# Transformer block with RoPE attention and top-2 mixture of experts

A Trainium2 kernel in raw Bass, and a series of changes to it. Each change is traced through the code, then its result is given.

The kernel runs four batches of 1024 tokens through attention and a mixture of eight experts, with the attention of batch 0 ahead of a hardware loop and that of batches 1 to 3 inside it. Inside the loop, the attention of batch b shares the engines with the expert layers of batch b - 1. SP issues the loads, the scratch copies and the stores; PE runs the matmuls into the PSUM tensors `S`, `OP`, `A` and `BB`; ACT, Pool and the Vector engine do the elementwise work. The query and key parts are staged in `parts`, which shares its memory with `nf`, and the output is built up in `acc`. Orders between engines come from semaphores that count upwards over all batches, with most thresholds computed from the batch number.

## The inputs

The reference program's inputs, by name, type and shape:

~~~text
L0_attn_x: float32 [4, 1024, 256]
L0_attn_Wq: float32 [256, 256]
L0_attn_bq: float32 [256]
L0_attn_Wk: float32 [256, 256]
L0_attn_bk: float32 [256]
L0_attn_Wv: float32 [256, 256]
L0_attn_bv: float32 [256]
L0_attn_Wo: float32 [256, 256]
L0_attn_bo: float32 [256]
L0_ffn_norm_weight: float32 [256]
L0_ffn_gate_weight: bfloat16 [8, 256]
L0_ffn_gate_bias: bfloat16 [8]
L0_ffn_mlp1_weight: bfloat16 [8, 512, 256]
L0_ffn_mlp1_bias: bfloat16 [8, 512]
L0_ffn_mlp2_weight: bfloat16 [8, 256, 256]
L0_ffn_mlp2_bias: bfloat16 [8, 256]
~~~

## The kernel

This version passes the check below. Parts that the changes do not touch are left out, as marked.

~~~python
from contextlib import ExitStack
import concourse.bass as bass
from concourse import mybir
FP32 = mybir.dt.float32
FP32R = mybir.dt.float32r
BF16 = mybir.dt.bfloat16
INT32 = mybir.dt.int32
ALU = mybir.AluOpType
ACT = mybir.ActivationFunctionType
AX_X = mybir.AxisListType.X
P = 128
B, L, E = 4, 1024, 256
H, HD = 16, 16
NE, TOPK, FI = 8, 2, 256
LIMIT, ALPHA, EPS = 7.0, 1.702, 1e-5
CT = E // P
TT = L // P
HG = 4
NG = H // HG
KT = L // P
STEPS = NG * KT
NCH = L // 512
SROWS = 6 * HD
MROWS = 2
VW = HD + 1
SCALE = HD ** -0.5
SAFE_SCORE = 60.0
Q_PARTS = (0, 0, 0, 1, 1, 2)
K_PARTS = (0, 1, 2, 0, 1, 0)
def block_kernel(nc, x, wqk, bqk, wv, bv, wo, nw, gate, gate_b, w1, b1, w2, b2, rope, ident_in, heads_in, rank_in,
                 out, safe_score=SAFE_SCORE):
    ctx = ExitStack()
    with ctx:
        def sb(name, shape, dt):
            return ctx.enter_context(nc.sbuf_tensor(name, shape, dt))
        def ps(name, shape, dt):
            return ctx.enter_context(nc.psum_tensor(name, shape, dt))
        def sem(name):
            return ctx.enter_context(nc.semaphore(name))
        def scratch(name, shape, dt):
            return nc.dram_tensor(name, shape, dt, kind="Internal").ap()
        qk_scr = scratch("qk_scr", (B, 2, 3, E, L), BF16)
        m_scr = scratch("m_scr", (B, MROWS, H, L), BF16)
        sum_scr = scratch("sum_scr", (B * NG, HG, L), FP32)
# ... lines 45 to 64 left out
        X = sb("X", [P, TT, E], FP32)
        X1 = sb("X1", [P, TT, E], FP32)
        xnT = sb("xnT", [P, CT, L], FP32)
        V = sb("V", [P, KT, H, VW], FP32)
# ... lines 69 to 71 left out
        O = sb("O", [P, NG, L], FP32)
# ... lines 73 to 94 left out
        scr16 = ffn[:, :].bitcast(BF16)
        parts = [scr16[:, i * 3 * L:(i + 1) * 3 * L].rearrange("p (a t) -> p a t", a=3) for i in (0, 1)]
        sq = scr16[:, 6 * L:7 * L]
        nf = scr16[:, 0:2 * L].rearrange("p (t c) -> p t c", c=E)
# ... lines 99 to 119 left out
        pick = sb("pick", [P, TT, NE], FP32)
        pickm = sb("pickm", [P, TT], FP32)
        oh1 = sb("oh1", [P, TT, NE], FP32)
        oh2 = sb("oh2", [P, TT, NE], FP32)
        lg2 = sb("lg2", [P, TT, NE], FP32)
        dtop = sb("dtop", [P, TT], FP32)
        etop = sb("etop", [P, TT], FP32)
        w_1 = sb("w_1", [P, TT], FP32)
        w_2 = sb("w_2", [P, TT], FP32)
        comb = sb("comb", [P, TT, NE], FP32)
        combh = sb("combh", [P, TT, NE], FP32)
        combT = ffn[0:NE, L:2 * L]
        S = ps("S", [P, 2, L], FP32)
        OP = ps("OP", [P, L], FP32)
        A = ps("A", [P, 512], FP32)
        BB = ps("BB", [P, 512], FP32)
        c_ld = sem("c_ld")
        passed = sem("passed")
        c_set = sem("c_set")
        x_ld = sem("x_ld")
        stat1, aggr1, var1_s, rstd1_s, xn_s = (sem(n) for n in ("stat1", "aggr1", "var1_s", "rstd1_s", "xn_s"))
        xt_mm, xnT_a, xnT_v = sem("xt_mm"), sem("xnT_a"), sem("xnT_v")
        qk_mm, qk_b, qk_sw, qk_sin, qk_cos, qk_rot = (sem(n) for n in ("qk_mm", "qk_b", "qk_sw", "qk_sin", "qk_cos", "qk_rot"))
        qk_p1, qk_sq, qk_r1, qk_p2, qk_p3 = (sem(n) for n in ("qk_p1", "qk_sq", "qk_r1", "qk_p2", "qk_p3"))
        scr_w = [sem("scr_w0"), sem("scr_w1")]
        nrm_mm, nrm_red, nsq_s, nsqa_s, bound_s, flag_s = (sem(n) for n in ("nrm_mm", "nrm_red", "nsq_s", "nsqa_s", "bound_s", "flag_s"))
        v_mm, v_done = sem("v_mm"), sem("v_done")
        ex_ld = [sem("ex_ld0"), sem("ex_ld1")]
        ex_mm, ex_red, ex_t = sem("ex_mm"), sem("ex_red"), sem("ex_t")
        m_set, m_w = sem("m_set"), sem("m_w")
        st_ld = [sem("st_ld0"), sem("st_ld1")]
        s_done, exp_done, av_done = sem("s_done"), sem("exp_done"), sem("av_done")
        o_ev, sum_w, sum_r, rec_s, rec_w, rec_r, on_s = (sem(n) for n in ("o_ev", "sum_w", "sum_r", "rec_s", "rec_w", "rec_r", "on_s"))
        x1_ld, y_mm, x1_s = sem("x1_ld"), sem("y_mm"), sem("x1_s")
        stat2, aggr2, var2_s, rstd2_s, xc_s = (sem(n) for n in ("stat2", "aggr2", "var2_s", "rstd2_s", "xc_s"))
        ss_s, ms_s, rrms_s, nf_s, nft_mm, nfT_a, nfT_v = (sem(n) for n in ("ss_s", "ms_s", "rrms_s", "nf_s", "nft_mm", "nfT_a", "nfT_v"))
        lg_mm, gating, dtop_s, etop_s, comb_s, ct_mm, combT_s, b2_mm, acc_s = (
            sem(n) for n in ("lg_mm", "gating", "dtop_s", "etop_s", "comb_s", "ct_mm", "combT_s", "b2_mm", "acc_s"))
        w1_ld = [sem("w1_ld0"), sem("w1_ld1")]
        w2_ld = [sem("w2_ld0"), sem("w2_ld1")]
        w2_s = sem("w2_s")
        m1_mm, g_s, l_s, th_s, t1_s, act_s, hi_s, lo_s, m2_mm, m2_ev = (
            sem(n) for n in ("m1_mm", "g_s", "l_s", "th_s", "t1_s", "act_s", "hi_s", "lo_s", "m2_mm", "m2_ev"))
        cb_s, fo_s, x2_s, out_w = sem("cb_s"), sem("fo_s"), sem("x2_s"), sem("out_w")
        CONST_LOADS = 15
        N_CONST_SET = 9
        M2 = STEPS
        x_v = x.rearrange("b (t p) c -> b p t c", p=P)
        out_v = out.rearrange("b (t p) c -> b p t c", p=P)
        block = ctx.enter_context(nc.Block())
        def wait_apart(engine, *waits):
            for signal, value in waits:
                engine.wait_ge(signal, value)
                engine.sem_inc(passed, 1)
        @block.sync
        def _(sp):
            for dst, src in (
                (wqk_sb[:, :, :], wqk.rearrange("(c p) n -> p c n", p=P)), (bqk_sb[:, :], bqk),
                (wv_sb[:, :, :], wv.rearrange("(c p) n -> p c n", p=P)), (bv_sb[:, :], bv[None, :].to_broadcast([P, E])),
                (wo_sb[:, :, :], wo.rearrange("g p n -> p g n")), (nw_sb[:, :], nw[None, :].to_broadcast([P, E])),
                (gate_sb[:, :, :], gate.rearrange("(c p) n -> p c n", p=P)),
                (gate_b_sb[:, :], gate_b[None, :].to_broadcast([P, NE])),
                (b1_sb[:, :, :, :], b1), (b2_sb[:, :], b2), (cos_sb[:, :], rope[0]), (sin_sb[:, :], rope[1]),
                (ident[:, :], ident_in), (rank[:, :], rank_in[None, :].to_broadcast([P, NE])),
            ):
                sp.dma_start(dst, src).then_inc(c_ld, 16)
            sp.dma_start(th_sb[0][:, 0:P], heads_in).then_inc(c_ld, 16)
            def load_x(b):
                sp.dma_start(X[:, :, :], x_v[b]).then_inc(x_ld, 16)
            def load_expert(fb, e):
                sp.dma_start(W1[:, e % 2, :, :], w1[e]).then_inc(w1_ld[e % 2], 16)
                sp.dma_start(W2b[:, e % 2, :, :], w2[e]).then_inc(w2_ld[e % 2], 16)
            def stack(b, g, slot, signal, shifts):
                for blk, (qp, kp) in enumerate(zip(Q_PARTS, K_PARTS)):
                    for t, dst, part in ((0, Qs, qp), (1, Ks, kp)):
                        src = qk_scr[b, t, part, HG * HD * g:HG * HD * (g + 1), :].rearrange("(j d) t -> d j t", d=HD)
                        sp.dma_start(dst[HD * blk:HD * (blk + 1), slot, :, :], src).then_inc(signal, 16)
                if shifts:
                    sp.dma_start(Qs[SROWS:SROWS + MROWS, slot, :, :], m_scr[b, :, HG * g:HG * (g + 1), :]).then_inc(signal, 16)
            def prep(b):
                for i in range(4):
                    sp.wait_ge(qk_p3, 4 * b + i + 1)
                    sp.dma_start(qk_scr[b, i // 2, :, P * (i % 2):P * (i % 2 + 1), :].rearrange("a p t -> p a t"),
                                 parts[i % 2]).then_inc(scr_w[i % 2], 16)
            def exact(b):
                wait_apart(sp, (scr_w[0], 32 * (b + 1)), (scr_w[1], 32 * (b + 1)), (flag_s, b + 1))
                flag = sp.value_load(exact_flag[0:1, bass.ds(b, 1)], min_val=0, max_val=1)
                with sp.If(flag > 0):
                    for g in range(NG):
                        if g >= 2:
                            sp.wait_ge(ex_mm, 128 * b + 32 * (g - 1))
                        stack(b, g, g % 2, ex_ld[g % 2], False)
                with sp.If(flag < 1):
                    sp.sem_inc(ex_ld[0], 384)
                    sp.sem_inc(ex_ld[1], 384)
                sp.wait_ge(m_set, 2 * (b + 1))
                sp.dma_start(m_scr[b].rearrange("r h t -> h r t"), Mt[:, :, :]).then_inc(m_w, 16)
                sp.wait_ge(m_w, 16 * (b + 1))
                stack(b, 0, 0, st_ld[0], True)
                stack(b, 1, 1, st_ld[1], True)
            def sums(b, g):
                G = NG * b + g
                sp.wait_ge(o_ev, G + 1)
                for j in range(HG):
                    sp.dma_start(sum_scr[G, j:j + 1, :], O[32 * j + HD:32 * j + HD + 1, g, :]).then_inc(sum_w, 16)
                sp.wait_ge(sum_w, 64 * (G + 1))
                sp.dma_start(sums_c[:, :], sum_scr[G].rearrange("h (j t) -> (h j) t", t=32)).then_inc(sum_r, 16)
                sp.wait_ge(rec_s, G + 1)
                sp.dma_start(rec_scr[G].rearrange("h (j t) -> (h j) t", t=32), rec_c[:, :]).then_inc(rec_w, 16)
                sp.wait_ge(rec_w, 16 * (G + 1))
                sp.wait_ge(on_s, G) if not (isinstance(G, int) and G == 0) else None
                for j in range(HG):
                    sp.dma_start(rec_b[32 * j:32 * (j + 1), :],
                                 rec_scr[G, j:j + 1, :].to_broadcast([32, L])).then_inc(rec_r, 16)
            def attention(b, fb):
                for s in range(STEPS):
                    g, kt = divmod(s, KT)
                    if fb is not None and s % 4 == 3 and s // 4 + 2 < NE:
                        e = s // 4
                        wait_apart(sp, (m1_mm, 64 * fb + 8 * (e + 1)))
                        sp.wait_ge(w2_s, NE * fb + e + 1)
                        load_expert(fb, e + 2)
                    if kt == KT - 1:
                        if g < 2:
                            sp.wait_ge(s_done, 128 * b + 32 * (g + 1))
                            stack(b, g + 2, g % 2, st_ld[g % 2], True)
                        sums(b, g)
            def experts_alone(fb):
                for e in range(NE - 2):
                    sp.wait_ge(m1_mm, 64 * fb + 8 * (e + 1))
                    sp.wait_ge(w2_s, NE * fb + e + 1)
                    load_expert(fb, e + 2)
            def store(fb):
                sp.wait_ge(x2_s, 2 * (fb + 1))
                sp.dma_start(out_v[fb], acc[:, :, :]).then_inc(out_w, 16)
            def load_x1(b):
                sp.dma_start(X1[:, :, :], x_v[b]).then_inc(x1_ld, 16)
            load_x(0)
            prep(0)
            exact(0)
            sp.wait_ge(xn_s, TT)
            load_x(1)
            load_x1(0)
            load_expert(0, 0)
            load_expert(0, 1)
            attention(0, None)
            with sp.Fori(1, B) as b:
                prep(b)
                exact(b)
                sp.wait_ge(xn_s, TT * (b + 1))
                sp.dma_start(X[:, :, :], x_v[bass.ds((b + 1) % B, 1)].rearrange("o p t c -> (o p) t c")).then_inc(x_ld, 16)
                attention(b, b - 1)
                store(b - 1)
                wait_apart(sp, (x2_s, 2 * b), (out_w, 16 * b))
                load_x1(b)
                load_expert(b, 0)
                load_expert(b, 1)
            experts_alone(B - 1)
            store(B - 1)
            sp.wait_ge(out_w, 16 * B)
            sp.wait_ge(x_ld, 16 * (B + 1))
        @block.tensor
        def _(pe):
            mm = nc.tensor.matmul
            def prep(b):
                if not isinstance(b, int):
                    pe.wait_ge(exp_done, 128 * b)
                for c in range(CT):
                    for t in range(TT):
                        if c == 0:
                            pe.wait_ge(xn_s, TT * b + t + 1)
# ... lines 291 to 294 left out
                for i in range(4):
# ... lines 296 to 302 left out
                    if i >= 1:
                        norms(b, i - 1)
                for hf in range(2):
                    pe.wait_ge(qk_b, 4 * b + 3 + hf)
                    for t in range(4):
                        for c in range(CT):
                            last = mm(S[:, hf, E * t:E * (t + 1)], xnT[:, c, P * (4 * hf + t):P * (4 * hf + t + 1)],
                                      wv_sb[:, c, :], start=c == 0, stop=c == CT - 1)
                    last.then_inc(v_mm, 1)
                    if hf == 0:
                        norms(b, 3)
            def norms(b, i):
                pe.wait_ge(qk_sq, 4 * b + i + 1)
                if i >= 1:
                    pe.wait_ge(nrm_red, 8 * b + 2 * i)
                mm(A[:, :], same_head[:, :], sq[:, 0:512], start=True, stop=True)
                mm(BB[:, :], same_head[:, :], sq[:, 512:1024], start=True, stop=True).then_inc(nrm_mm, 1)
            def exact(b):
                wait_apart(pe, (v_done, 2 * (b + 1)), (flag_s, b + 1))
                flag = pe.value_load(exact_flag[0:1, bass.ds(b, 1)], min_val=0, max_val=1)
                with pe.If(flag > 0):
                    for g in range(NG):
                        pe.wait_ge(ex_ld[g % 2], 384 * b + 192 * (g // 2 + 1))
                        for j in range(HG):
                            for t in range(TT):
                                i = 32 * g + 8 * j + t
                                if i >= 2:
                                    pe.wait_ge(ex_red, 128 * b + i - 1)
                                for n in range(NCH):
                                    last = mm(S[:, i % 2, 512 * n:512 * (n + 1)],
                                              Qs[0:SROWS, g % 2, j, P * t:P * (t + 1)],
                                              Ks[0:SROWS, g % 2, j, 512 * n:512 * (n + 1)], start=True, stop=True)
                                last.then_inc(ex_mm, 1)
                    pe.wait_ge(ex_red, 128 * (b + 1))
                    for t in range(TT):
                        last = nc.tensor.transpose(S[0:H, 0, P * t:P * (t + 1)], mx[:, t, :], ident[:, :])
                    last.then_inc(ex_t, 1)
                with pe.If(flag < 1):
                    pe.sem_inc(ex_mm, 128)
                    pe.sem_inc(ex_t, 1)
                pe.wait_ge(m_set, 2 * (b + 1))
            def post(b):
                pe.wait_ge(on_s, NG * (b + 1))
                for hf in range(2):
                    for t in range(4):
                        tok = P * (4 * hf + t)
                        for g in range(NG):
                            last = mm(S[:, hf, E * t:E * (t + 1)], O[:, g, tok:tok + P], wo_sb[:, g, :],
                                      start=g == 0, stop=g == NG - 1)
                    last.then_inc(y_mm, 1)
                for c, bank in ((0, A), (1, BB)):
                    for t in range(TT):
                        if c == 0:
                            pe.wait_ge(nf_s, TT * b + t + 1)
                        last = nc.tensor.transpose(bank[:, :].bitcast(BF16)[:, P * t:P * (t + 1)],
                                                   nf[:, t, P * c:P * (c + 1)], identb[:, :])
                    last.then_inc(nft_mm, 1)
                pe.wait_ge(nfT_a, b + 1)
                pe.wait_ge(nfT_v, b + 1)
                for t in range(TT):
                    for c in range(CT):
                        last = mm(OP[:, NE * t:NE * (t + 1)], nfT[:, c, P * t:P * (t + 1)], gate_sb[:, c, :],
                                  start=c == 0, stop=c == CT - 1)
                last.then_inc(lg_mm, 1)
                pe.wait_ge(comb_s, 3 * (b + 1))
                for t in range(TT):
                    last = nc.tensor.transpose(OP[0:NE, P * t:P * (t + 1)], comb[:, t, :], ident[:, :])
                last.then_inc(ct_mm, 1)
                pe.wait_ge(combT_s, b + 1)
                for hf in range(2):
                    for t in range(4):
                        tok = P * (4 * hf + t)
                        last = mm(S[:, hf, E * t:E * (t + 1)], combT[:, tok:tok + P], b2f[:, :], start=True, stop=True)
                    last.then_inc(b2_mm, 1)
            def scores(b, s, j):
                g, kt = divmod(s, KT)
                if j == 0 and kt == 0:
                    pe.wait_ge(st_ld[g % 2], 416 * b + 208 * (g // 2 + 1))
                if 4 * s + j >= 2:
                    pe.wait_ge(exp_done, 128 * b + 4 * s + j - 1)
                elif not isinstance(b, int):
                    pe.wait_ge(acc_s, 2 * b - 1 + j)
                for n in range(NCH):
                    last = mm(S[:, j % 2, 512 * n:512 * (n + 1)], Ks[0:SROWS + MROWS, g % 2, j, P * kt:P * (kt + 1)],
                              Qs[0:SROWS + MROWS, g % 2, j, 512 * n:512 * (n + 1)], start=True, stop=True)
                last.then_inc(s_done, 1)
            def values(b, s, n):
                g, kt = divmod(s, KT)
                if n == 0:
                    pe.wait_ge(exp_done, 128 * b + 4 * (s + 1))
                    if kt == 0 and not (isinstance(b, int) and b == 0 and g == 0):
                        pe.wait_ge(o_ev, NG * b + g)
                for j in range(HG):
                    last = mm(OP[32 * j:32 * j + VW, 512 * n:512 * (n + 1)], V[:, kt, HG * g + j, :],
                              probs[:, s % 2, j, 512 * n:512 * (n + 1)], start=kt == 0, stop=kt == KT - 1)
                if n == NCH - 1:
                    last.then_inc(av_done, 1)
            def expert_up(fb, s):
                u, it = divmod(s, 2)
                e, n = divmod(u, NCH)
                if n == 0 and it == 0:
                    pe.wait_ge(w1_ld[e % 2], 16 * (4 * fb + e // 2 + 1))
                if s >= 3:
                    pe.wait_ge(m2_ev, 2 * (M2 * fb + s - 2))
                for gl, bank in ((0, A), (1, BB)):
                    if gl and s >= 1:
                        pe.wait_ge(l_s, STEPS * fb + s)
                    if not gl and 1 <= s < 3:
                        pe.wait_ge(g_s, STEPS * fb + s)
                    for c in range(CT):
                        last = mm(bank[:, :], W1[:, e % 2, c, FI * gl + P * it:FI * gl + P * (it + 1)],
                                  nfT[:, c, 512 * n:512 * (n + 1)], start=c == 0, stop=c == CT - 1)
                    last.then_inc(m1_mm, 1)
            def expert_down(fb, s):
                if s < 2:
# ... lines 418 to 423 left out
                if s < STEPS:
                    pe.wait_ge(g_s, STEPS * fb + s + 1)
                else:
                    pe.wait_ge(m2_ev, 2 * (M2 * fb + s - 2))
                for q in range(2):
# ... lines 429 to 436 left out
            def attention(b, fb):
                for j in range(HG):
                    scores(b, 0, j)
                for s in range(STEPS):
                    for j in range(HG):
                        if s + 1 < STEPS:
                            scores(b, s + 1, j)
                        if j == 0 and fb is not None:
                            expert_up(fb, s)
                        if j == 1:
                            values(b, s, 0)
                        if j == 2 and fb is not None:
                            expert_down(fb, s)
                        if j == 3:
                            values(b, s, 1)
                if fb is not None:
                    expert_down(fb, STEPS)
                    expert_down(fb, STEPS + 1)
            pe.wait_ge(c_ld, 16 * (CONST_LOADS))
            pe.wait_ge(c_set, N_CONST_SET)
            prep(0)
# ... lines 458 to 469 left out
        @block.scalar
        def _(act):
            def prep(b):
                act.wait_ge(xt_mm, 2 * b + 1)
                nc.scalar.copy(xnT[:, 0, :], S[:, 0, :]).then_inc(xnT_a, 1)
                def biased(i):
                    act.wait_ge(qk_mm, 4 * b + i + 1)
                    if i >= 2:
                        act.wait_ge(qk_sw, 4 * b + i - 1)
                        act.wait_ge(qk_cos, 4 * b + i - 1)
                    nc.scalar.activation(qb[i % 2], S[:, i % 2, :], ACT.Identity, bias=bqk_sb[:, i:i + 1]).then_inc(qk_b, 1)
                biased(0)
                for i in range(4):
                    if i < 3:
                        biased(i + 1)
                    act.wait_ge(qk_rot, 4 * b + i + 1)
                    if i >= 2:
                        act.wait_ge(scr_w[i % 2], 32 * b + 16)
                    nc.scalar.copy(parts[i % 2][:, 0, :], rot[i % 2]).then_inc(qk_p1, 1)
                    if i >= 1:
                        act.wait_ge(nrm_mm, 4 * b + i)
                    nc.scalar.activation(sq, rot[i % 2], ACT.Square).then_inc(qk_sq, 1)
                    act.wait_ge(qk_r1, 4 * b + i + 1)
                    nc.scalar.copy(parts[i % 2][:, 1, :], sw[i % 2]).then_inc(qk_p2, 1)
            def post(b):
                for t in range(TT):
                    act.wait_ge(xc_s, TT * b + t + 1)
                    if t:
                        act.wait_ge(ss_s, TT * b + t)
                    nc.scalar.activation(sqs[:, :], xc[:, t, :], ACT.Square, accum_out=ss[:, t:t + 1]).then_inc(ss_s, 1)
                act.wait_ge(nft_mm, 2 * b + 1)
                nc.scalar.copy(nfT[:, 0, :], A[:, :].bitcast(BF16)).then_inc(nfT_a, 1)
                act.wait_ge(dtop_s, b + 1)
                nc.scalar.activation(etop[:, :], dtop[:, :], ACT.Exp).then_inc(etop_s, 1)
            def exps(b, s, j):
                act.wait_ge(s_done, 128 * b + 4 * s + j + 1)
                if j == 0 and s >= 2:
                    act.wait_ge(av_done, STEPS * b + s - 1)
                nc.scalar.activation(probs[:, s % 2, j, :], S[:, j % 2, :], ACT.Exp, scale=SCALE).then_inc(exp_done, 1)
            def tanh(fb, s):
                act.wait_ge(g_s, STEPS * fb + s + 1)
                if s >= 2:
                    act.wait_ge(act_s, STEPS * fb + s - 1)
                nc.scalar.activation(th_sb[s % 2], g_sb[s % 2], ACT.Tanh, scale=ALPHA / 2).then_inc(th_s, 1)
            def attention(b, fb):
                for j in range(HG):
                    exps(b, 0, j)
                for s in range(STEPS):
                    if s + 1 < STEPS:
                        exps(b, s + 1, 0)
                        exps(b, s + 1, 1)
                    if fb is not None:
                        tanh(fb, s)
                    if s + 1 < STEPS:
                        exps(b, s + 1, 2)
                        exps(b, s + 1, 3)
            act.wait_ge(c_ld, 16 * (CONST_LOADS))
            prep(0)
            attention(0, None)
            with act.Fori(1, B) as b:
                prep(b)
                post(b - 1)
# ... lines 532 to 536 left out
        def _(pool):
            def prep(b):
                pool.wait_ge(var1_s, b + 1)
                nc.gpsimd.tensor_tensor(rstd1[:, :], var1[:, :], half_pow[:, :], ALU.pow).then_inc(rstd1_s, 1)
                for i in range(4):
                    pool.wait_ge(qk_b, 4 * b + i + 1)
                    if i >= 2:
                        pool.wait_ge(qk_r1, 4 * b + i - 1)
                        pool.wait_ge(qk_sq, 4 * b + i - 1)
                    nc.gpsimd.tensor_tensor(rot[i % 2], qb[i % 2], cos_sb[:, :], ALU.mult).then_inc(qk_cos, 1)
                wait_apart(pool, (nsq_s, b + 1))
                nc.gpsimd.partition_all_reduce(nsqa[:, :], nsq2[:, :], P, bass.bass_isa.ReduceOp.max).then_inc(nsqa_s, 1)
            def normalise(b, g):
                G = NG * b + g
                pool.wait_ge(rec_r, 64 * (G + 1))
                nc.gpsimd.tensor_tensor(O[:, g, :], O[:, g, :], rec_b[:, :], ALU.mult).then_inc(on_s, 1)
            def post(b):
                pool.wait_ge(var2_s, b + 1)
                nc.gpsimd.tensor_tensor(rstd2[:, :], var2[:, :], half_pow[:, :], ALU.pow).then_inc(rstd2_s, 1)
                pool.wait_ge(ms_s, b + 1)
                nc.gpsimd.tensor_tensor(rrms[:, :], ms[:, :], half_pow[:, :], ALU.pow).then_inc(rrms_s, 1)
            def convert(fb, e):
                wait_apart(pool, (w2_ld[e % 2], 16 * (4 * fb + e // 2 + 1)), *[(m2_mm, M2 * fb + 4 * (e - 1))][:e // 2])
                nc.gpsimd.tensor_copy(W2[:, e % 2, :, :], W2b[:, e % 2, :, :]).then_inc(w2_s, 1)
            def low(fb, s):
                u, it = divmod(s, 2)
                if u >= 2:
                    pool.wait_ge(m2_mm, M2 * fb + 2 * (u - 1))
                pool.wait_ge(hi_s, STEPS * fb + s + 1)
                nc.gpsimd.tensor_tensor(act_lo[:, u % 2, it, :], act_sb[s % 2], act_hi[:, u % 2, it, :].bitcast(FP32),
                                        ALU.subtract).then_inc(lo_s, 1)
            def experts(b, fb):
                for s in range(STEPS):
                    if fb is not None:
                        if s == 0:
                            convert(fb, 0)
                            convert(fb, 1)
                        low(fb, s)
                        if s % 4 == 1 and s >= 5 and s // 4 + 1 < NE:
                            convert(fb, s // 4 + 1)
                    if b is not None and s >= KT and s % KT == 5:
                        normalise(b, s // KT - 1)
                if b is not None:
                    normalise(b, NG - 1)
            pool.wait_ge(c_ld, 16 * (CONST_LOADS))
            pool.wait_ge(c_set, N_CONST_SET)
            prep(0)
            experts(0, None)
            with pool.Fori(1, B) as b:
                prep(b)
                post(b - 1)
                experts(b, b - 1)
            post(B - 1)
            experts(None, B - 1)
        @block.vector
        def _(dve):
            v = nc.vector
            def norm_stats(src, st, mv, var, stat_s, aggr_s, var_s, b):
                for t in range(TT):
                    v.bn_stats(st[:, t, :], src[:, t, :]).then_inc(stat_s, 1)
                for t in range(TT):
                    wait_apart(dve, (stat_s, TT * b + t + 1))
                    v.bn_aggr(mv[:, t, :], st[:, t, :]).then_inc(aggr_s, 1)
                dve.wait_ge(aggr_s, TT * (b + 1))
                v.tensor_scalar(var[:, :], mv[:, :, 1], EPS, None, ALU.add).then_inc(var_s, 1)
            def prep(b):
                dve.wait_ge(x_ld, 16 * (b + 1))
                norm_stats(X, st1, mv1, var1, stat1, aggr1, var1_s, b)
                dve.wait_ge(rstd1_s, b + 1)
                if not isinstance(b, int):
                    dve.wait_ge(av_done, STEPS * b)
                for t in range(TT):
# ... lines 609 to 612 left out
                def r1(i):
                    dve.wait_ge(qk_p1, 4 * b + i + 1)
                    v.tensor_tensor(sw[i % 2], rot[i % 2], parts[i % 2][:, 0, :], ALU.subtract).then_inc(qk_r1, 1)
                def p3(i):
                    dve.wait_ge(qk_p2, 4 * b + i + 1)
                    v.tensor_tensor(parts[i % 2][:, 2, :], sw[i % 2], parts[i % 2][:, 1, :], ALU.subtract).then_inc(qk_p3, 1)
                def longest(i):
                    dve.wait_ge(nrm_mm, 4 * b + i + 1)
                    t, hf = divmod(i, 2)
                    v.reduce_max(nsq[:, t, 2 * hf:2 * hf + 1], A[:, :], AX_X).then_inc(nrm_red, 1)
                    v.reduce_max(nsq[:, t, 2 * hf + 1:2 * hf + 2], BB[:, :], AX_X).then_inc(nrm_red, 1)
                swap = [r ^ 1 for r in range(32)]
                for i in range(4):
# ... lines 626 to 641 left out
                v.reduce_max(nsq2[:, :], nsq[:, :, :], AX_X).then_inc(nsq_s, 1)
                for hf in range(2):
                    dve.wait_ge(v_mm, 2 * b + hf + 1)
                    v.tensor_tensor(V[:, 4 * hf:4 * hf + 4, :, 0:HD],
                                    S[:, hf, :].rearrange("p (t h d) -> p t h d", t=4, h=H),
                                    bv_sb[:, :].rearrange("p (h d) -> p h d", h=H)[:, None, :, :].to_broadcast([P, 4, H, HD]),
                                    ALU.add).then_inc(v_done, 1)
                dve.wait_ge(nsqa_s, b + 1)
                v.tensor_tensor(bound[:, :], nsqa[:, 0:1], nsqa[:, 1:2], ALU.mult).then_inc(bound_s, 1)
                dve.wait_ge(bound_s, b + 1)
                v.tensor_scalar(exact_flag[:, bass.ds(b, 1)], bound[:, :], (safe_score / SCALE) ** 2 / 1.05 if safe_score > 0 else -1.0,
                                None, ALU.is_gt).then_inc(flag_s, 1)
            def exact(b):
                wait_apart(dve, (flag_s, b + 1), *([] if isinstance(b, int) else [(m_w, 16 * b)]))
                flag = dve.value_load(exact_flag[0:1, bass.ds(b, 1)], min_val=0, max_val=1)
                with dve.If(flag > 0):
                    for i in range(128):
                        dve.wait_ge(ex_mm, 128 * b + i + 1)
                        v.reduce_max(mx[:, i % 8, i // 8:i // 8 + 1], S[:, i % 2, :], AX_X).then_inc(ex_red, 1)
                    dve.wait_ge(ex_t, b + 1)
                    v.tensor_scalar(Mt[:, 0, :], S[0:H, 0, :], -1.0, None, ALU.mult).then_inc(m_set, 1)
                    dve.wait_ge(m_set, 2 * b + 1)
                    v.scalar_tensor_tensor(Mt[:, 1, :], S[0:H, 0, :], -1.0, Mt[:, 0, :], ALU.mult, ALU.subtract).then_inc(m_set, 1)
                with dve.If(flag < 1):
                    v.memset(Mt[:, :, :], 0.0).then_inc(m_set, 1)
                    dve.sem_inc(m_set, 1)
                    dve.sem_inc(ex_red, 128)
            def post(b):
                dve.wait_ge(x1_ld, 16 * (b + 1))
                for hf in range(2):
                    dve.wait_ge(y_mm, 2 * b + hf + 1)
                    xh = X1[:, 4 * hf:4 * hf + 4, :].rearrange("p t c -> p (t c)")
                    v.tensor_tensor(xh, S[:, hf, :], xh, ALU.add).then_inc(x1_s, 1)
                dve.wait_ge(x1_s, 2 * (b + 1))
                norm_stats(X1, st2, mv2, var2, stat2, aggr2, var2_s, b)
                dve.wait_ge(rstd2_s, b + 1)
                for t in range(TT):
                    v.tensor_scalar(xc[:, t, :], X1[:, t, :], mv2[:, t, 0:1], rstd2[:, t:t + 1],
                                    ALU.subtract, ALU.mult).then_inc(xc_s, 1)
                dve.wait_ge(ss_s, TT * (b + 1))
                v.tensor_scalar(ms[:, :], ss[:, :], 1.0 / E, EPS, ALU.mult, ALU.add).then_inc(ms_s, 1)
                if not isinstance(b, int):
                    for k in range(2):
                        dve.wait_ge(scr_w[k], 32 * (b + 2))
                dve.wait_ge(rrms_s, b + 1)
                for t in range(TT):
                    v.scalar_tensor_tensor(nf[:, t, :], xc[:, t, :], rrms[:, t:t + 1], nw_sb[:, :],
                                           ALU.mult, ALU.mult).then_inc(nf_s, 1)
                dve.wait_ge(nft_mm, 2 * b + 2)
                v.tensor_copy(nfT[:, 1, :], BB[:, :].bitcast(BF16)).then_inc(nfT_v, 1)
                steps = [0]
                def link(ins):
                    steps[0] += 1
                    ins.then_inc(gating, 1)
                    dve.wait_ge(gating, GATING * b + steps[0])
                def over_experts(a):
                    return a[:, :, None].to_broadcast([P, TT, NE])
                def first_of(onehot, logits, top):
                    link(v.reduce_max(top[:, :], logits, AX_X))
                    link(v.tensor_tensor(pick[:, :, :], logits, over_experts(top), ALU.is_equal))
                    link(v.tensor_tensor(pick[:, :, :], pick[:, :, :], rank[:, None, :].to_broadcast([P, TT, NE]), ALU.mult))
                    link(v.reduce_max(pickm[:, :], pick[:, :, :], AX_X))
                    link(v.tensor_tensor(onehot[:, :, :], pick[:, :, :], over_experts(pickm), ALU.is_equal))
                GATING = 18
                dve.wait_ge(lg_mm, b + 1)
                link(v.tensor_tensor(lgb[:, :, :], OP[:, 0:TT * NE].rearrange("p (t e) -> p t e", e=NE),
                                     gate_b_sb[:, None, :].to_broadcast([P, TT, NE]), ALU.add))
                link(v.tensor_copy(lgt[:, :, :], lgb[:, :, :]))
                first_of(oh1, lgt[:, :, :], top1)
                link(v.scalar_tensor_tensor(lg2[:, :, :], oh1[:, :, :], -3.0e38, lgt[:, :, :], ALU.mult, ALU.add))
                first_of(oh2, lg2[:, :, :], top2)
                v.tensor_tensor(dtop[:, :], top2[:, :], top1[:, :], ALU.subtract).then_inc(dtop_s, 1)
                dve.wait_ge(etop_s, b + 1)
                link(v.tensor_scalar(w_2[:, :], etop[:, :], 1.0, None, ALU.add))
                link(v.reciprocal(w_1[:, :], w_2[:, :]))
                link(v.tensor_tensor(w_2[:, :], w_1[:, :], etop[:, :], ALU.mult))
                link(v.tensor_tensor(oh1[:, :, :], oh1[:, :, :], over_experts(w_1), ALU.mult))
                link(v.tensor_tensor(oh2[:, :, :], oh2[:, :, :], over_experts(w_2), ALU.mult))
                assert steps[0] == GATING
                v.tensor_tensor(comb[:, :, :], oh1[:, :, :], oh2[:, :, :], ALU.add).then_inc(comb_s, 1)
                dve.wait_ge(comb_s, 3 * b + 1)
                v.tensor_scalar(combh[:, :, :], comb[:, :, :], 0.5, None, ALU.mult).then_inc(comb_s, 2)
                dve.wait_ge(ct_mm, b + 1)
                v.tensor_copy(combT, OP[0:NE, :]).then_inc(combT_s, 1)
                for hf in range(2):
                    dve.wait_ge(b2_mm, 2 * b + hf + 1)
                    v.tensor_copy(acc[:, 4 * hf:4 * hf + 4, :].rearrange("p t c -> p (t c)"), S[:, hf, :]).then_inc(acc_s, 1)
            def output_out(b, g):
                G = NG * b + g
                dve.wait_ge(av_done, STEPS * b + KT * (g + 1))
                v.tensor_copy(O[:, g, :], OP[:, :]).then_inc(o_ev, 1)
            def reciprocals(b, g):
                G = NG * b + g
                dve.wait_ge(sum_r, 16 * (G + 1))
                v.reciprocal(rec_c[:, :], sums_c[:, :]).then_inc(rec_s, 1)
            def up_out(fb, s):
                u, it = divmod(s, 2)
                e = u // NCH
                n = STEPS * fb + s
                dve.wait_ge(m1_mm, 2 * n + 1)
                if s >= 2:
                    dve.wait_ge(act_s, n - 1)
                v.tensor_scalar(g_sb[s % 2], A[:, :], b1f[:, e, 0, it:it + 1], LIMIT, ALU.add, ALU.min).then_inc(g_s, 1)
                dve.wait_ge(m1_mm, 2 * n + 2)
                v.tensor_scalar(l_sb[s % 2], BB[:, :], b1f[:, e, 1, it:it + 1], 1.0 - LIMIT, ALU.add, ALU.max).then_inc(l_s, 1)
            def down_out(fb, s):
# ... lines 748 to 753 left out
                if s == 2:
                    dve.wait_ge(acc_s, 2 * (fb + 1))
                else:
                    dve.wait_ge(m2_ev, 2 * m)
                for q in range(2):
# ... lines 759 to 761 left out
            def activation(fb, s):
                u, it = divmod(s, 2)
                n = STEPS * fb + s
                dve.wait_ge(th_s, n + 1)
                v.scalar_tensor_tensor(th_sb[s % 2], th_sb[s % 2], 1.0, g_sb[s % 2], ALU.add, ALU.mult).then_inc(t1_s, 1)
                dve.wait_ge(t1_s, n + 1)
                dve.wait_ge(l_s, n + 1)
                if s >= 2:
                    dve.wait_ge(lo_s, n - 1)
                v.scalar_tensor_tensor(act_sb[s % 2], l_sb[s % 2], 1.0 + LIMIT, th_sb[s % 2], ALU.min, ALU.mult).then_inc(act_s, 1)
                dve.wait_ge(act_s, n + 1)
                if u >= 2:
                    dve.wait_ge(m2_mm, M2 * fb + 2 * (u - 1))
                v.tensor_copy(act_hi[:, u % 2, it, :], act_sb[s % 2]).then_inc(hi_s, 1)
            def attention(b, fb):
                for s in range(STEPS):
                    g, kt = divmod(s, KT)
                    if kt == 0 and g:
                        output_out(b, g - 1)
                    if fb is not None:
                        up_out(fb, s)
                        down_out(fb, s)
                        activation(fb, s)
                    if kt == 3 and g:
                        reciprocals(b, g - 1)
                output_out(b, NG - 1)
                if fb is not None:
                    down_out(fb, STEPS)
                    down_out(fb, STEPS + 1)
                    final(fb)
                reciprocals(b, NG - 1)
            def final(fb):
# ... lines 794 to 801 left out
                dve.wait_ge(fo_s, fb + 1)
                for hf in range(2):
                    r = slice(L * hf, L * (hf + 1))
                    v.tensor_tensor(accv[:, r], x1v[:, r], cb[:, r], ALU.add).then_inc(x2_s, 1)
            v.memset(half_pow[:, :], -0.5).then_inc(c_set, 1)
            v.memset(V[:, :, :, HD:VW], 1.0).then_inc(c_set, 1)
            v.memset(Ks[SROWS:SROWS + MROWS, :, :, :], 1.0).then_inc(c_set, 1)
            v.memset(OP[:, :], 0.0).then_inc(c_set, 1)
            dve.wait_ge(c_ld, 16 * (CONST_LOADS))
            v.tensor_copy(identb[:, :], ident[:, :]).then_inc(c_set, 1)
            v.tensor_copy(same_head[:, :], th_sb[0][:, 0:P]).then_inc(c_set, 1)
# ... lines 813 to 856 left out
def constants(np):
    inv = (1.0 / np.float32(10000.0) ** (np.arange(0, HD, 2, dtype=np.float32) / np.float32(HD))).astype(np.float32)
    ang = (np.arange(L, dtype=np.float32)[:, None] * inv[None, :]).astype(np.float32)
    ang = np.tile(np.repeat(ang, 2, axis=1).T, (P // HD, 1))
# ... lines 861 to 868 left out
def kernel(**inputs):
# ... lines 870 to 874 left out
    for name, a in {**layouts(_np, inputs), **constants(_np)}.items():
        a = _np.ascontiguousarray(a)
        arrays[f"in_{name}"] = a
        args[name] = nc.dram_tensor(f"in_{name}", a.shape, mybir.dt.from_np(a.dtype), kind="ExternalInput").ap()
    args["out"] = nc.dram_tensor("out_0", (B, L, E), FP32, kind="ExternalOutput").ap()
# ... lines 880 to 883 left out
~~~

## The check

Each version is built for the chip and then run in the instruction-level simulator with its race detector on. The run must end, and the outputs must be finite and agree with the reference within bounds. A version can fail by a data race (a PSUM bank conflict among them), a semaphore race, a deadlock, NaN or inf, wrong values, a read of memory that it has not written, or a refusal by the build. The simulator fills memory that was never written with NaN and refuses most reads of bytes that still belong to an earlier tile.

## Change 1, to the kernel above

~~~diff
--- before.py
+++ after.py
@@ -24,7 +24,7 @@
 MROWS = 2
 VW = HD + 1
 SCALE = HD ** -0.5
-SAFE_SCORE = 60.0
+SAFE_SCORE = 30.0
 Q_PARTS = (0, 0, 0, 1, 1, 2)
 K_PARTS = (0, 1, 2, 0, 1, 0)
 def block_kernel(nc, x, wqk, bqk, wv, bv, wo, nw, gate, gate_b, w1, b1, w2, b2, rope, ident_in, heads_in, rank_in,
@@ -270,7 +270,7 @@
                 sp.dma_start(X[:, :, :], x_v[bass.ds((b + 1) % B, 1)].rearrange("o p t c -> (o p) t c")).then_inc(x_ld, 16)
                 attention(b, b - 1)
                 store(b - 1)
-                wait_apart(sp, (x2_s, 2 * b), (out_w, 16 * b))
+                sp.wait_ge(x2_s, 2 * b)
                 load_x1(b)
                 load_expert(b, 0)
                 load_expert(b, 1)
@@ -725,6 +725,8 @@
                 v.tensor_copy(combT, OP[0:NE, :]).then_inc(combT_s, 1)
                 for hf in range(2):
                     dve.wait_ge(b2_mm, 2 * b + hf + 1)
+                    if not (isinstance(b, int) and b == 0) and hf == 0:
+                        dve.wait_ge(out_w, 16 * b)
                     v.tensor_copy(acc[:, 4 * hf:4 * hf + 4, :].rearrange("p t c -> p (t c)"), S[:, hf, :]).then_inc(acc_s, 1)
             def output_out(b, g):
                 G = NG * b + g
~~~

The change lowers `SAFE_SCORE` from 60 to 30 and moves the wait on `out_w` from SP, before `load_x1(b)`, to the Vector engine in `post`, before the first copy into `acc`. Two things are to be checked: whether `16 * b` on `out_w` covers every earlier store's read of `acc` before that copy, and whether every access to the old `X1` is finished once `x2_s` reaches `2 * b`.

Each `store(fb)` reads `acc` by DMA and adds 16 to `out_w`. Before `post(b)` come the stores of batches 0 to b - 1, which is b stores and exactly `16 * b`. The store of batch b first waits for `x2_s` at `2 * (b + 1)`, raised in `final` after `post(b)`, so it can supply none of that count. The wait stands at `hf == 0`, and the copy of the second half follows it in the same stream. Every earlier store's read of `acc` is over before either copy.

In `post`, only the Vector engine touches `X1`: the adds close on `x1_s`, the statistics on `stat2`, and the `xc` subtractions on `ss_s` by way of ACT. The two adds in `final` read `x1v` and raise `x2_s` by 1 each, so b batches give `2 * b` and `load_x1(b)` overwrites nothing in use.

`SAFE_SCORE` only selects a branch of `exact`. Both branches leave the same totals: 128 on `ex_mm` and `ex_red`, 1 on `ex_t`, 2 on `m_set`.

Verdict: it passes the check.

Result: the version passed the check.

## Change 2, on top of change 1

~~~diff
--- before.py
+++ after.py
@@ -141,7 +141,7 @@
         xt_mm, xnT_a, xnT_v = sem("xt_mm"), sem("xnT_a"), sem("xnT_v")
         qk_mm, qk_b, qk_sw, qk_sin, qk_cos, qk_rot = (sem(n) for n in ("qk_mm", "qk_b", "qk_sw", "qk_sin", "qk_cos", "qk_rot"))
         qk_p1, qk_sq, qk_r1, qk_p2, qk_p3 = (sem(n) for n in ("qk_p1", "qk_sq", "qk_r1", "qk_p2", "qk_p3"))
-        scr_w = [sem("scr_w0"), sem("scr_w1")]
+        scr_w = sem("scr_w")
         nrm_mm, nrm_red, nsq_s, nsqa_s, bound_s, flag_s = (sem(n) for n in ("nrm_mm", "nrm_red", "nsq_s", "nsqa_s", "bound_s", "flag_s"))
         v_mm, v_done = sem("v_mm"), sem("v_done")
         ex_ld = [sem("ex_ld0"), sem("ex_ld1")]
@@ -170,7 +170,7 @@
         def wait_apart(engine, *waits):
             for signal, value in waits:
                 engine.wait_ge(signal, value)
-                engine.sem_inc(passed, 1)
+            engine.sem_inc(passed, 1)
         @block.sync
         def _(sp):
             for dst, src in (
@@ -200,9 +200,9 @@
                 for i in range(4):
                     sp.wait_ge(qk_p3, 4 * b + i + 1)
                     sp.dma_start(qk_scr[b, i // 2, :, P * (i % 2):P * (i % 2 + 1), :].rearrange("a p t -> p a t"),
-                                 parts[i % 2]).then_inc(scr_w[i % 2], 16)
+                                 parts[i % 2]).then_inc(scr_w, 16)
             def exact(b):
-                wait_apart(sp, (scr_w[0], 32 * (b + 1)), (scr_w[1], 32 * (b + 1)), (flag_s, b + 1))
+                wait_apart(sp, (scr_w, 64 * (b + 1)), (flag_s, b + 1))
                 flag = sp.value_load(exact_flag[0:1, bass.ds(b, 1)], min_val=0, max_val=1)
                 with sp.If(flag > 0):
                     for g in range(NG):
@@ -236,7 +236,7 @@
                     g, kt = divmod(s, KT)
                     if fb is not None and s % 4 == 3 and s // 4 + 2 < NE:
                         e = s // 4
-                        wait_apart(sp, (m1_mm, 64 * fb + 8 * (e + 1)))
+                        sp.wait_ge(m1_mm, 64 * fb + 8 * (e + 1))
                         sp.wait_ge(w2_s, NE * fb + e + 1)
                         load_expert(fb, e + 2)
                     if kt == KT - 1:
@@ -378,10 +378,9 @@
                 g, kt = divmod(s, KT)
                 if j == 0 and kt == 0:
                     pe.wait_ge(st_ld[g % 2], 416 * b + 208 * (g // 2 + 1))
-                if 4 * s + j >= 2:
-                    pe.wait_ge(exp_done, 128 * b + 4 * s + j - 1)
-                elif not isinstance(b, int):
-                    pe.wait_ge(acc_s, 2 * b - 1 + j)
+                if not (isinstance(b, int) and b == 0 and 4 * s + j < 2):
+                    if 4 * s + j >= 2:
+                        pe.wait_ge(exp_done, 128 * b + 4 * s + j - 1)
                 for n in range(NCH):
                     last = mm(S[:, j % 2, 512 * n:512 * (n + 1)], Ks[0:SROWS + MROWS, g % 2, j, P * kt:P * (kt + 1)],
                               Qs[0:SROWS + MROWS, g % 2, j, 512 * n:512 * (n + 1)], start=True, stop=True)
@@ -484,7 +483,7 @@
                         biased(i + 1)
                     act.wait_ge(qk_rot, 4 * b + i + 1)
                     if i >= 2:
-                        act.wait_ge(scr_w[i % 2], 32 * b + 16)
+                        act.wait_ge(scr_w, 64 * b + 16 * (i - 1))
                     nc.scalar.copy(parts[i % 2][:, 0, :], rot[i % 2]).then_inc(qk_p1, 1)
                     if i >= 1:
                         act.wait_ge(nrm_mm, 4 * b + i)
@@ -494,7 +493,7 @@
             def post(b):
                 for t in range(TT):
                     act.wait_ge(xc_s, TT * b + t + 1)
-                    if t:
+                    if not (isinstance(b, int) and b == 0 and t == 0):
                         act.wait_ge(ss_s, TT * b + t)
                     nc.scalar.activation(sqs[:, :], xc[:, t, :], ACT.Square, accum_out=ss[:, t:t + 1]).then_inc(ss_s, 1)
                 act.wait_ge(nft_mm, 2 * b + 1)
@@ -680,9 +679,6 @@
                                     ALU.subtract, ALU.mult).then_inc(xc_s, 1)
                 dve.wait_ge(ss_s, TT * (b + 1))
                 v.tensor_scalar(ms[:, :], ss[:, :], 1.0 / E, EPS, ALU.mult, ALU.add).then_inc(ms_s, 1)
-                if not isinstance(b, int):
-                    for k in range(2):
-                        dve.wait_ge(scr_w[k], 32 * (b + 2))
                 dve.wait_ge(rrms_s, b + 1)
                 for t in range(TT):
                     v.scalar_tensor_tensor(nf[:, t, :], xc[:, t, :], rrms[:, t:t + 1], nw_sb[:, :],
~~~

The change merges the two `scr_w` semaphores, increments `passed` once per `wait_apart`, and edits several waits, removing that on `acc_s` in `scores` and that on `scr_w` before `nf`. Two things are to be checked: whether ACT's `scr_w` thresholds imply that the DMA reading the same `parts` buffer has finished, and whether `post`'s copies from `S` into `acc` finish before `scores` rewrites those banks.

SP issues the copy from `parts[0]` once `qk_p3` reaches 1 and the copy from `parts[1]` once it reaches 2, with no wait on `scr_w` between them. ACT's own work for i = 1 leads to that second value, so both copies can be in flight when ACT reaches i = 2 of batch 0. There it waits for 64 * 0 + 16 * 1 = 16 and then overwrites part of `parts[0]`. Each copy spans 128 partitions and runs on 16 engines that add 1 each. Eight engines done with both copies make 16 while the other eight still read `parts[0]`. The Trainium skill, page "DMA: Bandwidth & Descriptors", states that two DMAs in flight on one semaphore can fill each other's count.

In `scores`, the first two tiles of a looped batch lose the wait on `acc_s`, the count that `post`'s copies out of `S` raise. That is a second fault, and `nf` written over `parts[0]` without a `scr_w` wait is another. Both lie inside the loop, while the wait for 16 belongs to `prep(0)`, ahead of it.

Verdict: it fails with a semaphore race.

Result: the version failed with a semaphore race.

~~~text
SemaphoreRace: Activation (I-5222) waits for semaphore $123 scr_w >= 16, which can be met by SP (I-69) (incremented it to 16) and also by SP (I-71) (incremented it to 32): on hardware the wait may pass after either.
~~~

## Change 3, on top of change 1

~~~diff
--- before.py
+++ after.py
@@ -170,7 +170,7 @@
         def wait_apart(engine, *waits):
             for signal, value in waits:
                 engine.wait_ge(signal, value)
-                engine.sem_inc(passed, 1)
+            engine.sem_inc(passed, 1)
         @block.sync
         def _(sp):
             for dst, src in (
@@ -494,7 +494,7 @@
             def post(b):
                 for t in range(TT):
                     act.wait_ge(xc_s, TT * b + t + 1)
-                    if t:
+                    if not (isinstance(b, int) and b == 0 and t == 0):
                         act.wait_ge(ss_s, TT * b + t)
                     nc.scalar.activation(sqs[:, :], xc[:, t, :], ACT.Square, accum_out=ss[:, t:t + 1]).then_inc(ss_s, 1)
                 act.wait_ge(nft_mm, 2 * b + 1)
@@ -725,8 +725,6 @@
                 v.tensor_copy(combT, OP[0:NE, :]).then_inc(combT_s, 1)
                 for hf in range(2):
                     dve.wait_ge(b2_mm, 2 * b + hf + 1)
-                    if not (isinstance(b, int) and b == 0) and hf == 0:
-                        dve.wait_ge(out_w, 16 * b)
                     v.tensor_copy(acc[:, 4 * hf:4 * hf + 4, :].rearrange("p t c -> p (t c)"), S[:, hf, :]).then_inc(acc_s, 1)
             def output_out(b, g):
                 G = NG * b + g
~~~

The change increments `passed` once per `wait_apart` call, extends ACT's `ss_s` wait in `post` to `t == 0` of later batches, and removes the Vector engine's `out_w` wait. Two things are to be checked: whether consecutive waits in `wait_apart` each hold for their own value without an increment between them, and whether the store of `acc` has finished reading before `post` copies into `acc` again.

`wait_apart` places its waits one after another on one engine's stream. SP's call in `exact` names `scr_w[0]` and `scr_w[1]` at `32 * (b + 1)` and `flag_s` at `b + 1`. Each `wait_ge` compares its own semaphore, and `value_load` comes after all three. The counts only rise, so a wait that held still holds at the next. The single `engine.sem_inc(passed, 1)` enters none of these comparisons.

`store(b - 1)` reads `acc`, and `load_x1(b)` follows it on SP's queue. Both have 128 partitions outermost, so each is split over the same 16 DMA engines. The Trainium skill, page "DMA: Bandwidth & Descriptors", states that within one queue of one engine, when a later descriptor completes, an earlier one has finished reading. `post(b)` opens by waiting for `x1_ld` at `16 * (b + 1)`, the full count of b + 1 loads, so all 16 engines have completed `load_x1(b)`. Every engine is then past its reads of `acc` before the copies into `acc` begin.

Verdict: it passes the check.

Result: the version passed the check.

## Change 4, on top of change 3

~~~diff
--- before.py
+++ after.py
@@ -134,14 +134,13 @@
         A = ps("A", [P, 512], FP32)
         BB = ps("BB", [P, 512], FP32)
         c_ld = sem("c_ld")
-        passed = sem("passed")
         c_set = sem("c_set")
         x_ld = sem("x_ld")
         stat1, aggr1, var1_s, rstd1_s, xn_s = (sem(n) for n in ("stat1", "aggr1", "var1_s", "rstd1_s", "xn_s"))
         xt_mm, xnT_a, xnT_v = sem("xt_mm"), sem("xnT_a"), sem("xnT_v")
         qk_mm, qk_b, qk_sw, qk_sin, qk_cos, qk_rot = (sem(n) for n in ("qk_mm", "qk_b", "qk_sw", "qk_sin", "qk_cos", "qk_rot"))
         qk_p1, qk_sq, qk_r1, qk_p2, qk_p3 = (sem(n) for n in ("qk_p1", "qk_sq", "qk_r1", "qk_p2", "qk_p3"))
-        scr_w = [sem("scr_w0"), sem("scr_w1")]
+        scr_w = sem("scr_w")
         nrm_mm, nrm_red, nsq_s, nsqa_s, bound_s, flag_s = (sem(n) for n in ("nrm_mm", "nrm_red", "nsq_s", "nsqa_s", "bound_s", "flag_s"))
         v_mm, v_done = sem("v_mm"), sem("v_done")
         ex_ld = [sem("ex_ld0"), sem("ex_ld1")]
@@ -168,9 +167,10 @@
         out_v = out.rearrange("b (t p) c -> b p t c", p=P)
         block = ctx.enter_context(nc.Block())
         def wait_apart(engine, *waits):
+            waits = [(signal, value if isinstance(value, int) else engine.snap(value)) for signal, value in waits]
+            engine.wait_ge(c_ld, 16 * CONST_LOADS)
             for signal, value in waits:
                 engine.wait_ge(signal, value)
-            engine.sem_inc(passed, 1)
         @block.sync
         def _(sp):
             for dst, src in (
@@ -200,9 +200,9 @@
                 for i in range(4):
                     sp.wait_ge(qk_p3, 4 * b + i + 1)
                     sp.dma_start(qk_scr[b, i // 2, :, P * (i % 2):P * (i % 2 + 1), :].rearrange("a p t -> p a t"),
-                                 parts[i % 2]).then_inc(scr_w[i % 2], 16)
+                                 parts[i % 2]).then_inc(scr_w, 16)
             def exact(b):
-                wait_apart(sp, (scr_w[0], 32 * (b + 1)), (scr_w[1], 32 * (b + 1)), (flag_s, b + 1))
+                wait_apart(sp, (scr_w, 64 * (b + 1)), (flag_s, b + 1))
                 flag = sp.value_load(exact_flag[0:1, bass.ds(b, 1)], min_val=0, max_val=1)
                 with sp.If(flag > 0):
                     for g in range(NG):
@@ -236,7 +236,7 @@
                     g, kt = divmod(s, KT)
                     if fb is not None and s % 4 == 3 and s // 4 + 2 < NE:
                         e = s // 4
-                        wait_apart(sp, (m1_mm, 64 * fb + 8 * (e + 1)))
+                        sp.wait_ge(m1_mm, 64 * fb + 8 * (e + 1))
                         sp.wait_ge(w2_s, NE * fb + e + 1)
                         load_expert(fb, e + 2)
                     if kt == KT - 1:
@@ -484,7 +484,7 @@
                         biased(i + 1)
                     act.wait_ge(qk_rot, 4 * b + i + 1)
                     if i >= 2:
-                        act.wait_ge(scr_w[i % 2], 32 * b + 16)
+                        act.wait_ge(scr_w, 64 * b + 16 * (i - 1))
                     nc.scalar.copy(parts[i % 2][:, 0, :], rot[i % 2]).then_inc(qk_p1, 1)
                     if i >= 1:
                         act.wait_ge(nrm_mm, 4 * b + i)
@@ -680,9 +680,6 @@
                                     ALU.subtract, ALU.mult).then_inc(xc_s, 1)
                 dve.wait_ge(ss_s, TT * (b + 1))
                 v.tensor_scalar(ms[:, :], ss[:, :], 1.0 / E, EPS, ALU.mult, ALU.add).then_inc(ms_s, 1)
-                if not isinstance(b, int):
-                    for k in range(2):
-                        dve.wait_ge(scr_w[k], 32 * (b + 2))
                 dve.wait_ge(rrms_s, b + 1)
                 for t in range(TT):
                     v.scalar_tensor_tensor(nf[:, t, :], xc[:, t, :], rrms[:, t:t + 1], nw_sb[:, :],
@@ -725,6 +722,8 @@
                 v.tensor_copy(combT, OP[0:NE, :]).then_inc(combT_s, 1)
                 for hf in range(2):
                     dve.wait_ge(b2_mm, 2 * b + hf + 1)
+                    if not (isinstance(b, int) and b == 0) and hf == 0:
+                        dve.wait_ge(out_w, 16 * b)
                     v.tensor_copy(acc[:, 4 * hf:4 * hf + 4, :].rearrange("p t c -> p (t c)"), S[:, hf, :]).then_inc(acc_s, 1)
             def output_out(b, g):
                 G = NG * b + g
~~~

The change removes `passed`, makes `wait_apart` snap its values and wait on `c_ld` first, merges the `scr_w` semaphores, drops the `scr_w` wait before `nf`, and restores the `out_w` wait in `post`. Two things are to be checked: whether ACT's `scr_w` thresholds imply that the DMA reading the same `parts` buffer has finished, and whether the DMAs from `parts` finish before `post` writes the overlapping `nf`.

`parts[i % 2]` is sent out by four copies per batch, and all four now add 16 to the single `scr_w`. In `prep`, SP waits only on `qk_p3` between them, so copy 0 from `parts[0]` and copy 1 from `parts[1]` can run together. ACT has finished its own share of i = 1 when it comes to i = 2, where batch 0 gives a threshold of 16. Each copy covers 128 partitions on 16 engines, one increment per engine. If ten engines have finished copy 0 and six of those also copy 1, the count is 16, and six engines still read `parts[0]`. ACT then writes `parts[i % 2][:, 0, :]` under that read: 16 does not identify copy 0.

`nf` is `scr16[:, 0:2 * L]`, and `parts[0]` starts at the same column. Before writing `nf`, `post` now waits on `ss_s` and `rrms_s`, raised by ACT and Pool; ACT's last threshold is 64 * b + 32, short of the batch's 64 * (b + 1). This is a second fault, but `post` first runs in the loop, after `prep(0)`.

Verdict: it fails with a semaphore race.

Result: the version failed with a semaphore race.

~~~text
SemaphoreRace: Activation (I-5228) waits for semaphore $122 scr_w >= 16, which can be met by SP (I-69) (incremented it to 16) and also by SP (I-71) (incremented it to 32): on hardware the wait may pass after either.
~~~

## Change 5, on top of change 3

~~~diff
--- before.py
+++ after.py
@@ -170,7 +170,7 @@
         def wait_apart(engine, *waits):
             for signal, value in waits:
                 engine.wait_ge(signal, value)
-            engine.sem_inc(passed, 1)
+                engine.sem_inc(passed, 1)
         @block.sync
         def _(sp):
             for dst, src in (
@@ -270,7 +270,7 @@
                 sp.dma_start(X[:, :, :], x_v[bass.ds((b + 1) % B, 1)].rearrange("o p t c -> (o p) t c")).then_inc(x_ld, 16)
                 attention(b, b - 1)
                 store(b - 1)
-                sp.wait_ge(x2_s, 2 * b)
+                wait_apart(sp, (x2_s, 2 * b), (out_w, 16 * b))
                 load_x1(b)
                 load_expert(b, 0)
                 load_expert(b, 1)
~~~

The change increments `passed` after every wait in `wait_apart` again, and makes SP wait on both `x2_s` and `out_w` through it before `load_x1(b)`. Two things are to be checked: whether SP's `out_w` wait, carried through `x1_ld`, orders the store of `acc` before `post` copies into `acc` again, and whether each wait in `wait_apart` holds for its own value.

`store(b - 1)` is the b-th store, so after it SP's wait for `out_w` at `16 * b` needs all 16 increments of every store issued. SP then issues `load_x1(b)`, which adds 16 to `x1_ld`. On the Vector engine `post(b)` opens with `dve.wait_ge(x1_ld, 16 * (b + 1))`, the full count of b + 1 loads, and its copies into `acc` come later in the same stream. The chain runs from the end of the store to the load, and from the load to the copies. `post(0)` has no store before it. SP's new wait needs only a DMA already issued, so it closes no circle.

`wait_apart` here emits a wait on `x2_s`, an increment of `passed`, a wait on `out_w` and another increment, all on SP's stream ahead of `load_x1(b)`. Each `wait_ge` compares its own semaphore: `final` raises `x2_s` twice per batch, so `2 * b` stands for b finished batches. The increments touch only `passed` and change neither value.

Verdict: it passes the check.

Result: the version passed the check.

## Change 6, on top of change 3

~~~diff
--- before.py
+++ after.py
@@ -378,10 +378,9 @@
                 g, kt = divmod(s, KT)
                 if j == 0 and kt == 0:
                     pe.wait_ge(st_ld[g % 2], 416 * b + 208 * (g // 2 + 1))
-                if 4 * s + j >= 2:
-                    pe.wait_ge(exp_done, 128 * b + 4 * s + j - 1)
-                elif not isinstance(b, int):
-                    pe.wait_ge(acc_s, 2 * b - 1 + j)
+                if not (isinstance(b, int) and b == 0 and 4 * s + j < 2):
+                    if 4 * s + j >= 2:
+                        pe.wait_ge(exp_done, 128 * b + 4 * s + j - 1)
                 for n in range(NCH):
                     last = mm(S[:, j % 2, 512 * n:512 * (n + 1)], Ks[0:SROWS + MROWS, g % 2, j, P * kt:P * (kt + 1)],
                               Qs[0:SROWS + MROWS, g % 2, j, 512 * n:512 * (n + 1)], start=True, stop=True)
@@ -725,6 +724,8 @@
                 v.tensor_copy(combT, OP[0:NE, :]).then_inc(combT_s, 1)
                 for hf in range(2):
                     dve.wait_ge(b2_mm, 2 * b + hf + 1)
+                    if not (isinstance(b, int) and b == 0) and hf == 0:
+                        dve.wait_ge(out_w, 16 * b)
                     v.tensor_copy(acc[:, 4 * hf:4 * hf + 4, :].rearrange("p t c -> p (t c)"), S[:, hf, :]).then_inc(acc_s, 1)
             def output_out(b, g):
                 G = NG * b + g
~~~

The change removes the wait on `acc_s` for the first two score tiles of a batch in `scores` and restores the Vector engine's `out_w` wait in `post`. Two things are to be checked: whether `16 * b` on `out_w` covers every earlier store's read of `acc` before `post` rewrites it, and whether `post`'s copies from `S` into `acc` finish before `scores` rewrites those banks.

Stores 0 to b - 1 each add 16 to `out_w`, and the store of batch b waits for `x2_s` from `final`, which follows `post(b)`. The value `16 * b` is therefore the full count of all earlier stores, and `acc` is free when the first copy starts.

That copy reads `S[:, 0, :]`, filled by the PE matmuls that raise `b2_mm`, and raises `acc_s` when done. After those matmuls PE goes on to `scores(b + 1, 0, 0)`, which writes `S[:, 0, 0:512]`, the first bank of the same half. For `4 * s + j` below 2 no wait on `exp_done` or `acc_s` is emitted. Only `st_ld` remains, counting stack copies whose chain goes through `m_set` from `exact(b + 1)`; PE's `exact` opens on `v_done` from `prep`, ahead of `post`.

So PE can write the bank while the Vector engine reads it across the same 128 partitions. The Trainium skill, page "PSUM — Partial Sum Buffer", makes that a bank collision with corrupted reads, and the scores can also replace sums not yet copied.

Verdict: it fails with a data race.

Result: the version failed with a data race.

~~~text
PsumBankConflict: PSUM bank conflict (core 0): DVE READ(S) and the earlier PE WRITE(S) both use PSUM bank 0, partitions 0-31, and nothing orders them: the earlier instruction is PE instruction #969 and engine DVE is only synchronized with PE instructions through #964. Two engines may not access one 2048-byte PSUM bank within the same 32-partition quadrant at the same time, reads included and whether or not their bytes overlap (here partitions 0-127 on PE and 0-127 on DVE): the bank is one single-ported RAM per partition and the hardware does not arbitrate. On trn2 the NEFF runs to completion and NRT reports TRAINIUM_NC_ERROR_TYPE_PSUM_COLLISION (NRT_EXEC_COMPLETED_WITH_ERR, code 1004), a colliding read can return corrupted data and a colliding Activation or DVE write is mostly dropped; measured for every pairing of a PE write, an Activation read or write and a DVE read or write in one block, clean across quadrants and across banks. Order the two with a semaphore wait, or put them on different banks. (neuron-cc's scheduler fences such pairs, in a pass concourse does not run; Tile serializes the accesses to each PSUM bank.)
[cut]
~~~
